# A change to a kernel

A Trainium2 kernel in Tile for eight cores. Each change is traced through the code before it is run; then its result is given, and at the end why.

## The inputs

From the reference program:

~~~python
kernel_name = 'mk_seq_preln_d1_jaxref_r8_8ba3ef'
~~~

The reference program's inputs, by name, type and shape, before any split over the cores:

~~~text
L0_attn_x: bfloat16 [4, 1024, 128]
L0_attn_Wq: bfloat16 [128, 128]
L0_attn_bq: bfloat16 [128]
L0_attn_Wk: bfloat16 [128, 128]
L0_attn_bk: bfloat16 [128]
L0_attn_Wv: bfloat16 [128, 128]
L0_attn_bv: bfloat16 [128]
L0_attn_Wo: bfloat16 [128, 128]
L0_attn_bo: bfloat16 [128]
L0_ffn_Wg: bfloat16 [128, 8]
L0_ffn_Ws1: bfloat16 [128, 256]
L0_ffn_Ws3: bfloat16 [128, 256]
L0_ffn_Ws2: bfloat16 [256, 128]
L0_ffn_We1: bfloat16 [8, 128, 256]
L0_ffn_We3: bfloat16 [8, 128, 256]
L0_ffn_We2: bfloat16 [8, 256, 128]
~~~

## The kernel

This version passes the check below.

~~~python
from contextlib import ExitStack
import ml_dtypes
import numpy as np
from concourse import bass, mybir
BF = mybir.dt.bfloat16
FH = mybir.dt.float16
F32 = mybir.dt.float32
ACT = mybir.ActivationFunctionType
ALU = mybir.AluOpType
ENG = mybir.EngineType
EPS = 1e-5
H, NS = 16, 4
MASKED = -60000.0
SCALE = 1.0 / float(np.sqrt(8.0))
def input_shard_spec():
    return {"L0_attn_x": (("core_a", "core_b"), None, None)}
def kernel(tc, ins, outs):
    nc = tc.nc
    out = outs[0]
    x = ins["L0_attn_x"]
    par = nc.gpsimd.partition_id() & 1
    par_pe = {}
    k = np.arange(128)[:, None]
    i = np.arange(64)[None, :]
    masks = np.stack([np.where(k <= 2 * i + p, 0.0, MASKED) for p in range(2)], 0).astype(np.float16)
    mask_d = nc.inline_tensor(masks, name="causal_masks")
    hm = np.zeros((128, H, 128), np.float16)
    for h in range(H):
        hm[8 * h : 8 * h + 8, h, :] = 1.0
    hm_d = nc.inline_tensor(hm, name="head_masks")
    eyes = np.stack([np.eye(128, dtype=ml_dtypes.bfloat16).view(np.float16), np.eye(128, dtype=np.float16)], 1)
    id_d = nc.inline_tensor(eyes, name="idents_bf_fh")
    sel = np.zeros((8, 8, 128), np.float16)
    for e in range(8):
        sel[e, e, :] = 1.0
    sel_d = nc.inline_tensor(sel, name="expert_sel")
    with ExitStack() as st:
        cp = st.enter_context(tc.sbuf_pool(name="const", bufs=1))
        wk = st.enter_context(tc.sbuf_pool(name="work", bufs=2))
        pp = st.enter_context(tc.sbuf_pool(name="probs", bufs=8))
        sm = st.enter_context(tc.sbuf_pool(name="small", bufs=4))
        psS = st.enter_context(tc.psum_pool(name="psS", bufs=2))
        psA = st.enter_context(tc.psum_pool(name="psA", bufs=1))
        tl = st.enter_context(tc.sbuf_pool(name="tail", bufs=8))
        x4 = st.enter_context(tc.sbuf_pool(name="x2", bufs=NS))
        psH = st.enter_context(tc.psum_pool(name="psH", bufs=2))
        x_sb = cp.tile([128, 8, 128], BF, name="x_sb")
        xv = x[0].rearrange("(s p) d -> p s d", p=128)
        idents = cp.tile([128, 2, 128], FH, name="idents")
        ident, idh = idents[:, 0, :].bitcast(BF), idents[:, 1, :]
        wraw = cp.tile([128, 4, 128], BF, name="wraw")
        bqk = cp.tile([128, 2], BF, name="bqk")
        hmask = cp.tile([128, H, 128], FH, name="hmask")
        bvo = cp.tile([128, 2, 128], BF, name="bvo")
        cmask = cp.tile([128, 64], FH, name="cmask")
        xq = cp.tile([128, NS, 128], BF, name="xq")
        wg = cp.tile([128, 8], BF, name="wg")
        esel = cp.tile([8, 8, 128], FH, name="esel")
        w1 = cp.tile([128, 9, 256], BF, name="w1")
        w3 = cp.tile([128, 9, 256], BF, name="w3")
        w2 = cp.tile([128, 9, 2, 128], BF, name="w2")
        def attn_in(nm):
            return ins["L0_attn_" + nm]
        def ffn_in(nm):
            return ins["L0_ffn_" + nm]
        nc.sync.dma_start(out=x_sb[:, 0:2, :], in_=xv[:, 0:2, :])
        nc.scalar.dma_start(out=idents[:], in_=id_d[:, :, :])
        nc.sync.dma_start(out=wraw[:, 0, :], in_=attn_in("Wq")[:, :])
        nc.scalar.dma_start(out=wraw[:, 1, :], in_=attn_in("Wk")[:, :])
        nc.sync.dma_start(out=hmask[:, 0:8, :], in_=hm_d[:, 0:8, :])
        nc.sync.dma_start(out=bqk[:, 0:1], in_=attn_in("bq")[:, None])
        nc.sync.dma_start(out=bqk[:, 1:2], in_=attn_in("bk")[:, None])
        nc.gpsimd.dma_start(out=cmask[:], in_=mask_d[bass.ds(par, 1), :, :].rearrange("o k i -> (o k) i"))
        nc.sync.dma_start(out=x_sb[:, 2:4, :], in_=xv[:, 2:4, :])
        nc.sync.dma_start(out=wraw[:, 2, :], in_=attn_in("Wv")[:, :])
        nc.sync.dma_start(out=bvo[:, 0, :], in_=attn_in("bv")[None, :].to_broadcast([128, 128]))
        nc.sync.dma_start(out=hmask[:, 8:16, :], in_=hm_d[:, 8:16, :])
        nc.sync.dma_start(out=x_sb[:, 4:8, :], in_=xv[:, 4:8, :])
        nc.sync.dma_start(out=wraw[:, 3, :], in_=attn_in("Wo")[:, :])
        nc.sync.dma_start(out=bvo[:, 1, :], in_=attn_in("bo")[None, :].to_broadcast([128, 128]))
        nc.gpsimd.dma_start(
            out=xq[:], in_=x[0].rearrange("(j p t) d -> p j t d", p=128, t=2)[:, :, bass.ds(par, 1), :].rearrange("p j t d -> p j (t d)")
        )
        nc.sync.dma_start(out=wg[:], in_=ffn_in("Wg")[:, :])
        nc.sync.dma_start(out=esel[:], in_=sel_d[:, :, :])
        nc.sync.dma_start(out=w1[:, 8, :], in_=ffn_in("Ws1")[:, :])
        nc.sync.dma_start(out=w3[:, 8, :], in_=ffn_in("Ws3")[:, :])
        nc.sync.dma_start(out=w2[:, 8], in_=ffn_in("Ws2").rearrange("(c f) d -> f c d", f=128))
        nc.sync.dma_start(out=w1[:, 0:8, :], in_=ffn_in("We1").rearrange("e d f -> d e f"))
        nc.sync.dma_start(out=w3[:, 0:8, :], in_=ffn_in("We3").rearrange("e d f -> d e f"))
        for c in range(2):
            nc.sync.dma_start(out=w2[:, 0:8, c, :], in_=ffn_in("We2").rearrange("e (c f) d -> c f e d", f=128)[c])
        nhalf = cp.tile([128, 8], F32, name="nhalf")
        vaug = cp.tile([128, 8, H, 9], BF, name="vaug")
        bqkf = cp.tile([128, 2], F32, name="bqkf")
        idf = cp.tile([128, 128], F32, name="idf")
        wT = cp.tile([128, 3, 128], BF, name="wT")
        woT = cp.tile([128, 128], F32, name="woT")
        epst = cp.tile([128, 1], F32, name="epst")
        xn = cp.tile([128, 8, 128], FH, name="xn")
        xT = cp.tile([128, 8, 128], FH, name="xT")
        kT = cp.tile([128, 8, 128], FH, name="kT")
        qm = [cp.tile([128, H, 128], FH, name=f"qm{j}") for j in range(NS)]
        mv = cp.tile([128, 8, 2], F32, name="mv")
        rstd = cp.tile([128, 8], F32, name="rstd")
        xb = cp.tile([128, NS, 128], F32, name="xb")
        osb = [cp.tile([128, 128], BF, name=f"osb{j}") for j in range(NS)]
        every = [cp.tile([128, 8, 128], BF, name=f"every{j}") for j in range(NS)]
        xTq = xT[:].rearrange("p s t -> p (s t)").rearrange("p (j i t) -> p j i t", j=NS, t=2)
        sched = tc.manual_schedule(engines={ENG.PE, ENG.Activation, ENG.DVE, ENG.Pool})
        st.enter_context(sched)
        qs = {}
        def bn(src, mvt):
            stt = sm.tile([128, 6], F32, name="bnst")
            nc.vector.bn_stats(stt[:], src)
            nc.vector.bn_aggr(mvt, stt[:])
        def p_stats(j):
            stt = sm.tile([128, 2, 6], F32, name="bnst2")
            for n in range(2):
                nc.vector.bn_stats(stt[:, n, :], x_sb[:, 2 * j + n, :])
            for n in range(2):
                nc.vector.bn_aggr(mv[:, 2 * j + n, :], stt[:, n, :])
        def p_rstd_pool(j):
            sl = slice(2 * j, 2 * j + 2)
            ve = sm.tile([128, 2], F32, name="ve")
            nc.vector.tensor_scalar_add(ve[:], mv[:, sl, 1], EPS)
            nc.gpsimd.tensor_tensor(rstd[:, sl], ve[:], nhalf[:, 0:2], ALU.pow)
        def p_xn(j, eng):
            for s in (2 * j, 2 * j + 1):
                eng.tensor_scalar(xn[:, s, :], x_sb[:, s, :], mv[:, s, 0:1], rstd[:, s : s + 1], ALU.subtract, ALU.mult)
        def p_xT_mm(j):
            pt = psH.tile([128, 2, 128], FH, tag="hg", name="pt")
            for s in (2 * j, 2 * j + 1):
                nc.tensor.transpose(pt[:, s - 2 * j, :], xn[:, s, :], idh)
            return pt
        def p_xT_cp(j, pt):
            nc.vector.tensor_copy(xT[:, 2 * j : 2 * j + 2, :], pt[:])
        def p_qk_mm(j):
            pk = psH.tile([128, 512], F32, tag="hg", name="pk")
            nc.tensor.matmul(pk[:, 0:128], wT[:, 0, :], xTq[:, j, :, bass.ds(par_pe[0], 1)], start=True, stop=True)
            nc.tensor.matmul(pk[:, 256:512], wT[:, 1, :], xT[:, 2 * j : 2 * j + 2, :], start=True, stop=True)
            return pk
        def p_qk_cp(j, pk):
            q = wk.tile([128, 128], FH, name="q")
            qs[j] = q
            nc.vector.tensor_scalar_add(q[:], pk[:, 0:128], bqkf[:, 0:1])
            kp = pk[:, 256:512].rearrange("p (s t) -> p s t", s=2)
            kt = kT[:, 2 * j : 2 * j + 2, :]
            if j < 2:
                nc.scalar.activation(kt, kp, ACT.Identity, bias=bqkf[:, 1:2])
            else:
                nc.vector.tensor_scalar_add(kt, kp, bqkf[:, 1:2])
        def p_qm(j, eng, h0, n):
            eng.tensor_tensor(qm[j][:, h0 : h0 + n, :], qs[j][:].unsqueeze(1).to_broadcast([128, n, 128]), hmask[:, h0 : h0 + n, :], ALU.mult)
        def p_v_mm(j):
            pv_ = psH.tile([128, 2, 128], F32, tag="hg", name="pvp")
            for s in (2 * j, 2 * j + 1):
                nc.tensor.matmul(pv_[:, s - 2 * j, :], xT[:, s, :], wT[:, 2, :], start=True, stop=True)
            return pv_
        def p_v_cp(j, pv_):
            for s in (2 * j, 2 * j + 1):
                nc.vector.tensor_tensor(
                    vaug[:, s, :, 0:8],
                    pv_[:, s - 2 * j, :].rearrange("p (h d) -> p h d", h=H),
                    bvo[:, 0, :].rearrange("p (h d) -> p h d", h=H),
                    ALU.add,
                )
        def p_wT_mm(n):
            pw = psH.tile([128, 128], BF, tag="hg", name="pw")
            nc.tensor.transpose(pw[:], wraw[:, n, :], ident)
            return pw
        def p_wT_cp(n, pw):
            nc.vector.tensor_copy(woT[:] if n == 3 else wT[:, n, :], pw[:])
        units = []
        for j in range(NS):
            order = [2 * j, 2 * j + 1] + list(range(2 * j))
            for kb in order:
                if kb == 2 * j + 1:
                    units.append((j, kb, list(range(16)), 64))
                else:
                    units.append((j, kb, list(range(8)), 0))
                    units.append((j, kb, list(range(8, 16)), 0))
        n_u = len(units)
        s_tiles, p_tiles, pv_t = {}, {}, {}
        last_of = {j: max(u for u in range(n_u) if units[u][0] == j) for j in range(NS)}
        pv_left = {j: sum(len(un[2]) for un in units if un[0] == j) for j in range(NS)}
        pv_first = {j: True for j in range(NS)}
        def e_qk(u):
            j, kb, heads, c0 = units[u]
            n = len(heads)
            s = psS.tile([128, 1024], F32, tag="S", name="S")
            s_tiles[u] = s
            for g in range(2):
                hs = heads[g * n // 2 : (g + 1) * n // 2]
                m = kb >= 2 * j
                nc.tensor.matmul(
                    s[:, 512 * g : 512 * (g + 1)], kT[:, kb, :], qm[j][:, hs[0] : hs[-1] + 1, c0:128], start=True, stop=not m
                )
                if m:
                    sv = s[:, 512 * g : 512 * (g + 1)].rearrange("p (h q) -> p h q", h=n // 2)[:, :, 0:64]
                    nc.tensor.matmul(sv, idh, cmask[:].unsqueeze(1).to_broadcast([128, n // 2, 64]), start=False, stop=True)
        def e_exp(u):
            j, kb, heads, c0 = units[u]
            n, w = len(heads), 128 - c0
            p = pp.tile([128, n, w], BF, tag="P", name="P")
            p_tiles[u] = p
            nc.scalar.activation(p[:], s_tiles.pop(u)[:].rearrange("p (h q) -> p h q", h=n), ACT.Exp, scale=SCALE)
        def e_pv(u):
            j, kb, heads, c0 = units[u]
            if j not in pv_t:
                pv_t[j] = psA.tile([128, H, 9], F32, tag="pv", name="pv")
            p = p_tiles.pop(u)
            for a, h in enumerate(heads):
                pv_left[j] -= 1
                nc.tensor.matmul(
                    pv_t[j][c0:128, h, :], p[:, a, :], vaug[:, kb, h, :], start=pv_first[j], stop=pv_left[j] == 0, skip_group_check=True
                )
                pv_first[j] = False
        x1s, x2Ts, ys = {}, {}, {}
        def misc(shape, dt, name):
            return psA.tile(shape, dt, tag="misc", name=name)
        attn = {}
        def normalise(j):
            pv = pv_t[j]
            rl = sm.tile([128, H], F32, name="rl")
            a = wk.tile([128, H, 8], F32, name="a")
            attn[j] = a
            return [
                lambda: nc.vector.reciprocal(rl[:], pv[:, :, 8]),
                lambda: nc.vector.tensor_tensor(a[:], pv[:, :, 0:8], rl[:].unsqueeze(2).to_broadcast([128, H, 8]), ALU.mult),
            ]
        def g_post(j):
            a = attn[j]
            aT = wk.tile([128, 128], F32, name="aT")
            pt = []
            def tr_a():
                pt.append(misc([128, 128], F32, "pat"))
                nc.tensor.transpose(pt[0][:], a[:].rearrange("p h d -> p (h d)"), idf[:])
            yield [tr_a, lambda: nc.vector.tensor_copy(aT[:], pt[0][:])]
            po = misc([128, 128], F32, "po")
            nc.tensor.matmul(po[:], aT[:], woT[:], start=True, stop=True)
            yield None
            x1 = tl.tile([128, 128], F32, tag="x1", name="x1")
            x1s[j] = x1
            mv2 = sm.tile([128, 2], F32, name="mv2")
            stt = sm.tile([128, 6], F32, name="bnst")
            ve = sm.tile([128, 1], F32, name="ve2")
            yield [
                lambda: nc.vector.tensor_tensor(x1[:], po[:], xb[:, j, :], ALU.add),
                lambda: nc.vector.bn_stats(stt[:], x1[:]),
                lambda: nc.vector.bn_aggr(mv2[:], stt[:]),
                lambda: nc.vector.tensor_scalar_add(ve[:], mv2[:, 1:2], EPS),
            ]
            r2 = sm.tile([128, 1], F32, name="r2")
            nc.gpsimd.tensor_tensor(r2[:], ve[:], nhalf[:, 0:1], ALU.pow)
            yield None
            xn2 = wk.tile([128, 128], FH, name="xn2")
            x2T = x4.tile([128, 9, 128], FH, tag="x2T", name="x2T")
            x2Ts[j] = x2T
            pt2 = []
            def tr_x():
                pt2.append(misc([128, 128], FH, "pt2"))
                nc.tensor.transpose(pt2[0][:], xn2[:], idh)
            yield [
                lambda: nc.vector.tensor_scalar(xn2[:], x1[:], mv2[:, 0:1], r2[:], ALU.subtract, ALU.mult),
                tr_x,
                lambda: nc.vector.tensor_copy(x2T[:, 8, :], pt2[0][:]),
            ]
            pg = misc([128, 8], F32, "pg")
            pgs[j] = pg
            nc.tensor.matmul(pg[:], x2T[:, 8, :], wg[:], start=True, stop=True)
            yield None
        pgs, ths = {}, {}
        def e_gate(j):
            ths[j] = sm.tile([128, 8], F32, name="th")
            nc.scalar.activation(ths[j][:], pgs.pop(j)[:], ACT.Tanh, scale=0.5)
        def topk(th, dt):
            g = sm.tile([128, 8], F32, name="g")
            m8 = sm.tile([128, 8], F32, name="m8")
            den = sm.tile([128, 1], F32, name="den")
            rest = sm.tile([128, 8], F32, name="rest")
            rden = sm.tile([128, 1], F32, name="rden")
            seln = sm.tile([128, 8], F32, name="seln")
            wgt = sm.tile([128, 8], dt, name="wgt")
            return wgt, [
                lambda: nc.vector.tensor_scalar(g[:], th[:], 0.5, 0.5, ALU.mult, ALU.add),
                lambda: nc.vector.max(m8[:], g[:]),
                lambda: nc.vector.memset(m8[:, 2:8], -1.0),
                lambda: nc.vector.tensor_tensor(den[:], m8[:, 0:1], m8[:, 1:2], ALU.add),
                lambda: nc.vector.match_replace(rest[:], m8[:], g[:], 0.0),
                lambda: nc.vector.reciprocal(rden[:], den[:]),
                lambda: nc.vector.tensor_tensor(seln[:], g[:], rest[:], ALU.subtract),
                lambda: nc.vector.tensor_scalar(wgt[:], seln[:], rden[:], None, ALU.mult),
            ]
        def g_route(j):
            wgt, ops = topk(ths[j], FH)
            yield ops[:4]
            yield None
            yield ops[4:]
            pwt = misc([8, 128], FH, "pwt")
            nc.tensor.transpose(pwt[:], wgt[:], idh)
            yield None
            wgT = sm.tile([8, 128], FH, name="wgT")
            yield [lambda: nc.vector.tensor_copy(wgT[:], pwt[:])]
            x2T = x2Ts[j]
            for c in range(2):
                pb = misc([128, 4, 128], F32, "pb")
                for e in range(4):
                    nc.tensor.matmul(pb[:, e, :], esel[:, 4 * c + e, :], wgT[:], start=True, stop=True)
                yield None
                yield [
                    lambda pb=pb, c=c: nc.vector.tensor_tensor(
                        x2T[:, 4 * c : 4 * c + 4, :], pb[:], x2T[:, 8, :].unsqueeze(1).to_broadcast([128, 4, 128]), ALU.mult
                    )
                ]
            yield None
        def mm_h(o, j, e):
            for f in range(2):
                nc.tensor.matmul(o[:, f, :], w1[:, e, 128 * f : 128 * f + 128], x2Ts[j][:, 8, :], start=True, stop=True)
        def mm_g(o, j, e):
            for f in range(2):
                nc.tensor.matmul(o[:, f, :], w3[:, e, 128 * f : 128 * f + 128], x2Ts[j][:, e, :], start=True, stop=True)
        def mm_y(j, b, e, first, last):
            for f in range(2):
                nc.tensor.matmul(ys[j][:], b[:, f, :], w2[:, e, f, :], start=first and f == 0, stop=last and f == 1)
        prods = {}
        def wide_h(s, j, es):
            for n, e in enumerate(es):
                mm_h(s[:, n], j, e)
        def wide_g(s, j, es):
            for n, e in enumerate(es):
                mm_g(s[:, n], j, e)
        def wide_silu(h, es):
            a = tl.tile([128, len(es), 2, 128], BF, tag="tsilu", name="tsilu")
            nc.scalar.activation(a[:], h[:, 0 : len(es)], ACT.Silu)
            return a
        def wide_prod(a, g, j, es, k):
            b = tl.tile([128, len(es), 2, 128], BF, tag="tprod", name="tprod")
            nc.vector.scalar_tensor_tensor(b[:], a[:], k, g[:, 0 : len(es)], ALU.mult, ALU.mult)
            for n, e in enumerate(es):
                prods[j, e] = b[:, n]
        JOBS = ((8,), (0, 1), (2, 3), (4, 5), (6, 7))
        def phase2():
            jobs = [(j, es) for j in range(NS) for es in JOBS]
            post = g_post(NS - 1)
            route = None
            def post_dve():
                nonlocal route
                if pgs:
                    e_gate(NS - 1)
                    route = g_route(NS - 1)
                for op in next(route or post, None) or ():
                    op()
            def post_pe():
                next(route or post, None)
            def e_y(j, es):
                if es == JOBS[0]:
                    ys[j] = psA.tile([128, 128], F32, tag="misc" if j == 2 else "pv", name="y")
                for e in es:
                    mm_y(j, prods[j, e], e, e == 8, e == 7)
                if es == JOBS[-1]:
                    nc.vector.scalar_tensor_tensor(osb[j][:], ys[j][:], 1.0 / 3.0, x1s[j][:], ALU.mult, ALU.add)
                    send(j)
            for op in normalise(NS - 1):
                op()
            for n, (j, es) in enumerate(jobs):
                if n % 3 < 2:
                    s = psS.tile([128, 2, 2, 2, 128], F32, tag="S", name="hgw")
                    h, g = s[:, 0], s[:, 1]
                else:
                    h, g = [psH.tile([128, 2, 2, 128], F32, tag="hg", name="hgw2")[:] for _ in range(2)]
                wide_h(h, j, es)
                wide_g(g, j, es)
                a = wide_silu(h, es)
                if n >= 2:
                    e_y(*jobs[n - 2])
                post_dve()
                post_pe()
                wide_prod(a, g, j, es, 1.0)
            for n in (2, 1):
                e_y(*jobs[-n])
        ov = out.rearrange("b (j p t) d -> j p b t d", j=NS, t=2)
        def send(j):
            inc = cc.remote_dma_broadcast_einops(every[j][:], osb[j][:], remote_sem=cc.sems[j], repeat="R p f -> S p R f")
            cc.wait_inc(cc.sems[j], inc, acquire=[every[j][:]])
            nc.sync.dma_start(out=ov[j], in_=every[j][:].rearrange("p (b t) d -> p b t d", t=2))
        cc = st.enter_context(tc.collective(replica_groups=[list(range(8))], shared_outs=[e[:] for e in every], sems=NS))
        warm = cp.tile([128, 512], FH, name="warm")
        nc.vector.memset(warm[:], 0.0)
        nc.vector.memset(epst[:], EPS)
        nc.gpsimd.memset(nhalf[:], -0.5)
        nc.gpsimd.memset(vaug[:, :, :, 8:9], 1.0)
        nc.gpsimd.tensor_copy(idf[:], ident)
        wps = psA.tile([128, 512], F32, tag="misc", name="wps")
        def warm_up(n, w=512):
            for _ in range(n):
                nc.tensor.matmul(wps[:, 0:w], warm[:, 0:128], warm[:, 0:w], start=True, stop=True)
        warm_up(4)
        par_pe[0] = nc.tensor.partition_id() & 1
        warm_up(1)
        p_stats(0)
        sd = sm.tile([128, 2], F32, name="sd")
        nc.scalar.activation(sd[:], mv[:, 0:2, 1], ACT.Sqrt, bias=epst[:])
        nc.vector.reciprocal(rstd[:, 0:2], sd[:])
        pw = psH.tile([128, 2, 128], BF, tag="hg", name="pwqk")
        for n in range(2):
            nc.tensor.transpose(pw[:, n, :], wraw[:, n, :], ident)
            warm_up(3, 128)
        nc.scalar.copy(wT[:, 0:2, :], pw[:])
        nc.scalar.preload_act_table(ACT.Exp)
        p_xn(0, nc.vector)
        pt = p_xT_mm(0)
        warm_up(4, 128)
        p_xT_cp(0, pt)
        p_stats(1)
        p_rstd_pool(1)
        nc.vector.tensor_copy(bqkf[:], bqk[:])
        pk = p_qk_mm(0)
        warm_up(4)
        p_qk_cp(0, pk)
        p_qm(0, nc.vector, 0, 4)
        p_qm(0, nc.vector, 4, 4)
        e_qk(0)
        p_xn(1, nc.vector)
        pt = p_xT_mm(1)
        p_qm(0, nc.vector, 8, 8)
        e_qk(1)
        p_xT_cp(1, pt)
        pk = p_qk_mm(1)
        e_exp(0)
        e_exp(1)
        p_qk_cp(1, pk)
        e_qk(2)
        pw = p_wT_mm(2)
        p_qm(1, nc.vector, 0, 4)
        p_qm(1, nc.vector, 4, 4)
        p_wT_cp(2, pw)
        def g_prologue():
            yield [lambda: p_stats(2), lambda: p_rstd_pool(2)]
            pvp0 = p_v_mm(0)
            yield None
            yield [lambda: p_v_cp(0, pvp0), lambda: p_qm(1, nc.vector, 8, 8)]
            pw = p_wT_mm(3)
            yield None
            nc.gpsimd.tensor_tensor(xb[:], xq[:], bvo[:, 1, :].unsqueeze(1).to_broadcast([128, NS, 128]), ALU.add)
            yield [lambda: p_xn(2, nc.vector), lambda: p_wT_cp(3, pw)]
            pvp1 = p_v_mm(1)
            pt2 = p_xT_mm(2)
            yield None
            yield [lambda: p_xT_cp(2, pt2), lambda: p_v_cp(1, pvp1)]
            pk2 = p_qk_mm(2)
            yield None
            yield [lambda: p_qk_cp(2, pk2), lambda: p_stats(3), lambda: p_rstd_pool(3)]
            pvp2 = p_v_mm(2)
            yield None
            p_qm(2, nc.gpsimd, 0, 4)
            yield [lambda: p_v_cp(2, pvp2)]
            yield None
            p_qm(2, nc.gpsimd, 4, 4)
            yield [lambda: p_xn(3, nc.vector)]
            yield None
            p_qm(2, nc.gpsimd, 8, 4)
            yield []
            pt3 = p_xT_mm(3)
            yield None
            p_qm(2, nc.gpsimd, 12, 4)
            yield [lambda: p_xT_cp(3, pt3)]
            yield None
            yield []
            pk3 = p_qk_mm(3)
            yield None
            yield [lambda: p_qk_cp(3, pk3)]
            yield None
            p_qm(3, nc.gpsimd, 0, 4)
            yield []
            pvp3 = p_v_mm(3)
            yield None
            yield [lambda: p_v_cp(3, pvp3)]
            for g in range(4, H, 4):
                p_qm(3, nc.gpsimd, g, 4)
                yield None
                yield []
            yield None
        def g_slot_post(j):
            yield from g_post(j)
            yield from g_route(j)
        def resume(queue):
            while queue:
                r = next(queue[0], "end")
                if r != "end":
                    return r
                queue.pop(0)
            return None
        def weave(streams):
            streams = [list(x) for x in streams if x]
            while streams:
                for x in streams:
                    x.pop(0)()
                streams = [x for x in streams if x]
        pros, posts = [g_prologue()], []
        pend_pv, phase, fin = [], "dve", []
        for u in range(n_u):
            if u > 1:
                e_exp(u)
            for j in list(pgs):
                e_gate(j)
            if 3 <= u + 1 < n_u:
                e_qk(u + 1)
            fresh = any(w >= 0 and units[w][0] != units[u][0] for w in (u - 1, u - 2))
            pend_pv.append((u + (3 if fresh else 2 if u < 8 else 1), u))
            streams = [normalise(j) for j in fin]
            posts.extend(g_slot_post(j) for j in fin)
            fin = []
            for dl, v in sorted(pend_pv):
                if dl <= u:
                    e_pv(v)
                    pend_pv.remove((dl, v))
                    if pv_left[units[v][0]] == 0 and units[v][0] < NS - 1:
                        fin.append(units[v][0])
            if phase == "dve" and posts:
                streams.append(resume(posts))
                phase = "pe" if posts else "dve"
            streams = [[f for x in streams if x for f in x], resume(pros)]
            weave(streams)
            if phase == "pe":
                resume(posts)
                phase = "dve"
            resume(pros)
        nc.scalar.preload_act_table_set("silu_and_others")
        for dl, v in sorted(pend_pv):
            e_pv(v)
        assert not posts
        phase2()
~~~

## The check

Each version is built for the chip and then run in the instruction-level simulator with its race detector on. The run must end, and the outputs must be finite and agree with the reference within bounds. A version can fail by a data race, a semaphore race, a deadlock, NaN or inf, wrong values, a read of memory that it has not written, or a refusal by the build. The simulator fills memory that was never written with NaN and refuses most reads of bytes that still belong to an earlier tile. Tile gives a tile its slot at its first write; tiles of one tag take their slots in the order in which the code first writes them, while other ready work may be reordered; a deadlock over slots is found when the kernel is built.

## Change 1, to the kernel above

~~~diff
--- before.py
+++ after.py
@@ -231,12 +231,12 @@
             ]
         def g_post(j):
             a = attn[j]
+            yield []
+            pt = misc([128, 128], F32, "pat")
+            nc.tensor.transpose(pt[:], a[:].rearrange("p h d -> p (h d)"), idf[:])
+            yield None
             aT = wk.tile([128, 128], F32, name="aT")
-            pt = []
-            def tr_a():
-                pt.append(misc([128, 128], F32, "pat"))
-                nc.tensor.transpose(pt[0][:], a[:].rearrange("p h d -> p (h d)"), idf[:])
-            yield [tr_a, lambda: nc.vector.tensor_copy(aT[:], pt[0][:])]
+            yield [lambda: nc.vector.tensor_copy(aT[:], pt[:])]
             po = misc([128, 128], F32, "po")
             nc.tensor.matmul(po[:], aT[:], woT[:], start=True, stop=True)
             yield None
@@ -257,15 +257,11 @@
             xn2 = wk.tile([128, 128], FH, name="xn2")
             x2T = x4.tile([128, 9, 128], FH, tag="x2T", name="x2T")
             x2Ts[j] = x2T
-            pt2 = []
-            def tr_x():
-                pt2.append(misc([128, 128], FH, "pt2"))
-                nc.tensor.transpose(pt2[0][:], xn2[:], idh)
-            yield [
-                lambda: nc.vector.tensor_scalar(xn2[:], x1[:], mv2[:, 0:1], r2[:], ALU.subtract, ALU.mult),
-                tr_x,
-                lambda: nc.vector.tensor_copy(x2T[:, 8, :], pt2[0][:]),
-            ]
+            yield [lambda: nc.vector.tensor_scalar(xn2[:], x1[:], mv2[:, 0:1], r2[:], ALU.subtract, ALU.mult)]
+            pt2 = misc([128, 128], FH, "pt2")
+            nc.tensor.transpose(pt2[:], xn2[:], idh)
+            yield None
+            yield [lambda: nc.vector.tensor_copy(x2T[:, 8, :], pt2[:])]
             pg = misc([128, 8], F32, "pg")
             pgs[j] = pg
             nc.tensor.matmul(pg[:], x2T[:, 8, :], wg[:], start=True, stop=True)
@@ -293,6 +289,8 @@
                 lambda: nc.vector.tensor_scalar(wgt[:], seln[:], rden[:], None, ALU.mult),
             ]
         def g_route(j):
+            yield []
+            yield None
             wgt, ops = topk(ths[j], FH)
             yield ops[:4]
             yield None
@@ -342,20 +340,10 @@
         JOBS = ((8,), (0, 1), (2, 3), (4, 5), (6, 7))
         def phase2():
             jobs = [(j, es) for j in range(NS) for es in JOBS]
-            post = g_post(NS - 1)
-            route = None
-            def post_dve():
-                nonlocal route
-                if pgs:
-                    e_gate(NS - 1)
-                    route = g_route(NS - 1)
-                for op in next(route or post, None) or ():
-                    op()
-            def post_pe():
-                next(route or post, None)
+            posts.append(g_slot_post(NS - 1))
             def e_y(j, es):
                 if es == JOBS[0]:
-                    ys[j] = psA.tile([128, 128], F32, tag="misc" if j == 2 else "pv", name="y")
+                    ys[j] = psA.tile([128, 128], F32, tag="pv", name="y")
                 for e in es:
                     mm_y(j, prods[j, e], e, e == 8, e == 7)
                 if es == JOBS[-1]:
@@ -363,20 +351,32 @@
                     send(j)
             for op in normalise(NS - 1):
                 op()
+            prev = None
             for n, (j, es) in enumerate(jobs):
                 if n % 3 < 2:
                     s = psS.tile([128, 2, 2, 2, 128], F32, tag="S", name="hgw")
                     h, g = s[:, 0], s[:, 1]
                 else:
                     h, g = [psH.tile([128, 2, 2, 128], F32, tag="hg", name="hgw2")[:] for _ in range(2)]
+                if state["posts"] == "pe" and posts:
+                    resume(posts)
+                    state["posts"] = "dve"
+                for i in list(pgs):
+                    e_gate(i)
                 wide_h(h, j, es)
                 wide_g(g, j, es)
                 a = wide_silu(h, es)
                 if n >= 2:
                     e_y(*jobs[n - 2])
-                post_dve()
-                post_pe()
-                wide_prod(a, g, j, es, 1.0)
+                if posts:
+                    for op in resume(posts) or ():
+                        op()
+                    state["posts"] = "pe"
+                if prev:
+                    wide_prod(*prev)
+                prev = (a, g, j, es, 1.0)
+            assert not posts
+            wide_prod(*prev)
             for n in (2, 1):
                 e_y(*jobs[-n])
         ov = out.rearrange("b (j p t) d -> j p b t d", j=NS, t=2)
@@ -435,44 +435,40 @@
         p_qm(1, nc.vector, 0, 4)
         p_qm(1, nc.vector, 4, 4)
         p_wT_cp(2, pw)
+        pvp = p_v_mm(0)
+        p_qm(1, nc.vector, 8, 8)
+        p_stats(2)
+        p_rstd_pool(2)
+        p_v_cp(0, pvp)
+        p_xn(2, nc.vector)
         def g_prologue():
-            yield [lambda: p_stats(2), lambda: p_rstd_pool(2)]
-            pvp0 = p_v_mm(0)
-            yield None
-            yield [lambda: p_v_cp(0, pvp0), lambda: p_qm(1, nc.vector, 8, 8)]
+            yield []
+            pt2 = p_xT_mm(2)
             pw = p_wT_mm(3)
             yield None
             nc.gpsimd.tensor_tensor(xb[:], xq[:], bvo[:, 1, :].unsqueeze(1).to_broadcast([128, NS, 128]), ALU.add)
-            yield [lambda: p_xn(2, nc.vector), lambda: p_wT_cp(3, pw)]
+            yield [lambda: p_xT_cp(2, pt2), lambda: p_wT_cp(3, pw)]
+            pk2 = p_qk_mm(2)
             pvp1 = p_v_mm(1)
-            pt2 = p_xT_mm(2)
-            yield None
-            yield [lambda: p_xT_cp(2, pt2), lambda: p_v_cp(1, pvp1)]
-            pk2 = p_qk_mm(2)
-            yield None
-            yield [lambda: p_qk_cp(2, pk2), lambda: p_stats(3), lambda: p_rstd_pool(3)]
+            yield None
+            yield [lambda: p_qk_cp(2, pk2), lambda: p_v_cp(1, pvp1)]
+            p_qm(2, nc.gpsimd, 0, 4)
             pvp2 = p_v_mm(2)
             yield None
-            p_qm(2, nc.gpsimd, 0, 4)
-            yield [lambda: p_v_cp(2, pvp2)]
-            yield None
             p_qm(2, nc.gpsimd, 4, 4)
+            yield [lambda: p_v_cp(2, pvp2), lambda: p_stats(3)]
+            p_rstd_pool(3)
+            yield None
+            p_qm(2, nc.gpsimd, 8, 4)
             yield [lambda: p_xn(3, nc.vector)]
-            yield None
-            p_qm(2, nc.gpsimd, 8, 4)
-            yield []
             pt3 = p_xT_mm(3)
             yield None
             p_qm(2, nc.gpsimd, 12, 4)
             yield [lambda: p_xT_cp(3, pt3)]
-            yield None
-            yield []
             pk3 = p_qk_mm(3)
             yield None
             yield [lambda: p_qk_cp(3, pk3)]
-            yield None
             p_qm(3, nc.gpsimd, 0, 4)
-            yield []
             pvp3 = p_v_mm(3)
             yield None
             yield [lambda: p_v_cp(3, pvp3)]
@@ -498,36 +494,44 @@
                     x.pop(0)()
                 streams = [x for x in streams if x]
         pros, posts = [g_prologue()], []
-        pend_pv, phase, fin = [], "dve", []
+        pend_pv, fin = [], []
+        state = {"pros": "dve", "posts": "dve"}
+        def pe_phase(name, queue):
+            if state[name] == "pe" and queue:
+                resume(queue)
+                state[name] = "dve"
+                return []
+            if queue:
+                r = resume(queue)
+                if queue:
+                    state[name] = "pe"
+                return r or []
+            return []
         for u in range(n_u):
+            for j in list(pgs):
+                e_gate(j)
             if u > 1:
                 e_exp(u)
-            for j in list(pgs):
-                e_gate(j)
             if 3 <= u + 1 < n_u:
                 e_qk(u + 1)
-            fresh = any(w >= 0 and units[w][0] != units[u][0] for w in (u - 1, u - 2))
-            pend_pv.append((u + (3 if fresh else 2 if u < 8 else 1), u))
             streams = [normalise(j) for j in fin]
             posts.extend(g_slot_post(j) for j in fin)
             fin = []
+            post_ops = pe_phase("posts", posts)
+            if state["posts"] == "dve" and posts:
+                post_ops = pe_phase("posts", posts)
+            weave([pe_phase("pros", pros)])
+            weave([[f for x in streams for f in x]])
+            weave([post_ops])
+            fresh = any(w >= 0 and units[w][0] != units[u][0] for w in (u - 1, u - 2))
+            pend_pv.append((u + (3 if fresh else 2 if u < 8 else 1), u))
             for dl, v in sorted(pend_pv):
                 if dl <= u:
                     e_pv(v)
                     pend_pv.remove((dl, v))
                     if pv_left[units[v][0]] == 0 and units[v][0] < NS - 1:
                         fin.append(units[v][0])
-            if phase == "dve" and posts:
-                streams.append(resume(posts))
-                phase = "pe" if posts else "dve"
-            streams = [[f for x in streams if x for f in x], resume(pros)]
-            weave(streams)
-            if phase == "pe":
-                resume(posts)
-                phase = "dve"
-            resume(pros)
         nc.scalar.preload_act_table_set("silu_and_others")
         for dl, v in sorted(pend_pv):
             e_pv(v)
-        assert not posts
         phase2()
~~~

### Trace

1. Diff inventory, in order.
   - g_post: the `pat` transpose moves from a DVE lambda to a PE phase, with a leading `yield []` (tag misc).
   - g_post: `pt2` is split the same way (tags misc, x2T).
   - g_route: one empty pair is put in front.
   - phase2: `posts` and `state` are used in place of the local generator, y for j=2 moves from misc to pv, and `wide_prod` is deferred by one job (psS, psH, tprod).
   - Before the loop: v_mm(0), qm(1,8,8), stats(2), rstd(2), v_cp(0) and xn(2) are hoisted.
   - g_prologue: re-cut into fewer phases (psH, qm[2], qm[3], kT, vaug).
   - Main loop: `pe_phase` replaces the two resumes, e_pv moves to the end, and e_gate goes before e_exp.

2. g_post. `a = attn[j]` needs normalise(j) to have been called. In iteration u, `streams = [normalise(j) for j in fin]` runs before the posts phase, so `attn[j]` exists. The first phase yields `[]`, and the transpose of `a` is issued in the next iteration, after the weave has run the normalise ops. Order holds.

3. g_route and the gate. pg is written in the fifth PE phase. `pe_phase("posts")` is then called again in the same iteration, which only reaches the new `yield []`. The next iteration starts with `e_gate(j)`, which sets ths[j], and only then does a later DVE phase call `topk(ths[j], FH)`. The empty pair closes that question.

4. Pace of posts. One PE phase and one DVE phase run per iteration, because of the second call under `if state["posts"] == "dve" and posts`. g_slot_post has 5+6=11 pairs. For j=2 the last unit is 20 (counted in step 7), its e_pv is due at 21, and its post begins at 22 and ends about 33, inside 36 iterations. In phase2, j=3 takes n=0..11, while its x2T is first read at n=15. `assert not posts` holds.

5. phase2 slots. The psS tile of n=3 needs n=0 released, and wide_prod(0) is issued at n=1. The psH pair of n=5 needs n=2's product, issued at n=3. e_y(jobs[n-2]) needs the product of n-2, issued at n-1. After the loop, `wide_prod(*prev)` precedes the last two e_y. Tag pv (bufs=1): normalise(3) reads pv_t[3] before y of j=0 is first written at n=2, and each osb read comes before the next y. No slot cycle is seen.

6. Hoisted code. `pvp = p_v_mm(0)` comes after `p_wT_cp(2, pw)`, so wT[:,2] is written. p_xn(2) follows stats(2) and the Pool pow. vaug chunk 0 is ready before unit 0's e_pv at u=2. psH tiles: pwqk, pt, pk and so on each have their copy in the code before their slot is wanted again.

7. Unit numbering.
   - j=0: kb 0 gives two units and kb 1 gives one, so 0..2.
   - j=1: order [2,3,0,1] gives 2+1+2+2=7, so 3..9.
   - j=2: order [4,5,0,1,2,3] starts at 10. Unit 10 = (2,4,heads 0-7), unit 11 = (2,4,heads 8-15), unit 12 = (2,5,all). It has 11 units, 10..20.
   - j=3: 21..35, n_u=36.

8. Pace of pros. The loop has one `weave([pe_phase("pros", pros)])` per iteration. In `pe_phase`, state "pe" resumes once and returns `[]`; state "dve" resumes once and returns the ops. So exactly one yield is consumed per iteration. The earlier loop consumed two. Does the shorter g_prologue make up for that? By hand:
   - u=0: `yield []`.
   - u=1: xT_mm(2), wT_mm(3).
   - u=2: xb; xT_cp(2), wT_cp(3).
   - u=3: qk_mm(2), v_mm(1).
   - u=4: qk_cp(2), v_cp(1).
   - u=5: `p_qm(2, nc.gpsimd, 0, 4)`, v_mm(2).
   - u=6: `p_qm(2, nc.gpsimd, 4, 4)`; v_cp(2), stats(3).
   - u=7: rstd_pool(3).
   - u=8: `p_qm(2, nc.gpsimd, 8, 4)`; xn(3).
   - u=9: xT_mm(3).
   - u=10: `p_qm(2, nc.gpsimd, 12, 4)`; xT_cp(3).

9. Readers against that table. vaug chunk 1: unit 3 is fresh, so due at 6, and v_cp(1) is at u=4; it holds. kT block 4 is written at u=4 and first read by e_qk(10) at u=9; it holds. qm[2] heads 0-7: written at u=5 and 6, read at u=9; holds.

10. qm[2] heads 8-15. In iteration u=10, `e_qk(u + 1)` issues unit 11 near the top, before `weave([pe_phase("pros", pros)])`. With n=8, group g=1 takes hs = heads 12..15 and reads `qm[j][:, hs[0] : hs[-1] + 1, c0:128]` = qm[2][:, 12:16, :]. The only writer of those bytes is `p_qm(2, nc.gpsimd, 12, 4)`, reached later in the same iteration. Is there another writer? qm tiles are named const tiles (bufs=1), written only by p_qm, and no pre-loop line touches qm[2]. Nothing can order a later-coded write before this read: dependencies follow code order, so the Pool write becomes a write-after-read behind the matmul. PE therefore reads 4x128 fp16 per partition that were never written.

11. Is anything met earlier? Chunk 3: qk_mm(3) at u=11, qk_cp(3) at u=12, first qm(3) at u=13, the last well before e_qk(21) at u=20. Unit 12 reads all heads of qm[2] in iteration 11, after the write. The psH pairs of u=1 and u=3 have their copies at u=2 and u=4, so there is no slot deadlock. Engines are legal: the Pool ops touch SBUF only.

12. Weighing. One fault is certain on every schedule: the unit 11 matmul reads heads 12-15 of qm[2] one phase early. Those bytes hold the simulator's NaN fill, so NaN could be named instead, but the unwritten read is met first, at the matmul itself. The ordering is all tracked, so no race is expected. The forecast is a read of memory never written.

Verdict before the run: it reads memory that it has not written, or goes out of bounds (chance of passing: 4 in 100).

### Result

The version read memory that it had not written, or went out of bounds.

~~~text
concourse.bass_interp.WorkerFailure: Worker process crashed during simulation: 1 (exit code 1), 2 (exit code 1), 3 (exit code 1), 4 (exit code 1), 5 (exit code 1), 6 (exit code 1), 7 (exit code 1), 8 (exit code 1)
Worker 1 raised RuntimeError: Attempt to read data for sbuf tensor qm2_173 (id: 31) accessed memory that's uninitialized
(The other workers' errors are in this exception's `raised`, and on stderr.)
~~~

## Trying a fix

Steps 8 and 10 found this fault. The message's `qm2_173` is the named tile `qm[2]`, read in SBUF while uninitialized by unit 11 for heads 12-15. The missing write must be coded by iteration 9; moving it beside `p_xT_mm(3)` keeps the new phases and their pace.

~~~diff
--- before.py
+++ after.py
@@ -462,7 +462,7 @@
             p_qm(2, nc.gpsimd, 8, 4)
             yield [lambda: p_xn(3, nc.vector)]
+            p_qm(2, nc.gpsimd, 12, 4)
             pt3 = p_xT_mm(3)
             yield None
-            p_qm(2, nc.gpsimd, 12, 4)
             yield [lambda: p_xT_cp(3, pt3)]
             pk3 = p_qk_mm(3)
~~~

Heads 12-15 are now written in iteration 9, before `e_qk(11)` in iteration 10, and `qs[2]` still holds its tile. No slot or byte is added. The hidden risk is the serial posts queue: j=0 spans 5-16, j=1 16-27, j=2 starts at 27 and ends at n=2 of `phase2`, j=3 at n=13, before its x2T is read at n=15. `misc`, `pv`, `S` and `hg` readers still precede the next writers, so a pass is likely. Chance of passing: 89 in 100.

The patched version passed the check.

The run confirms that writing heads 12 to 15 of `qm[2]` at u=9, ahead of `e_qk(11)` at u=10, cures the fault; the patched version was not run on a chip. The patch only moves a Pool write one resume earlier, so that the unit 11 matmul now waits for it, and keeps the new phases. The margin is one trip; the write could also stand beside heads 8 to 11 at u=8.

## Why change 1 failed

The rule comes from the code: a read needs its write earlier in code order, because Tile builds its dependencies from that order. A write coded later becomes a write that waits for the read.

Two resumes per trip protected these lines in the passing kernel. They put the write of heads 12 to 15 in resume 17, at u=8.

A chip would be harmed too (not run): the four heads would be scored from stale SBUF bytes.

The trace in hindsight. The forecast was right, and by the real cause. Step 10 decided it, from the unit numbers of step 7 and the one-resume table of step 8; all three hold when recounted.

Step 4 is false in its trips, though its conclusion holds. `resume` works only on `queue[0]`, so the posts run one after another: j=0 starts at u=5, j=1 at u=16 and j=2 at u=27, not 22. The post of j=2 is still open when the 36 trips end. It finishes in phase2 at n=2, where j=3 starts. The post of j=3 ends at n=13, not 11, still before its x2T is read at n=15, and leaves `posts` empty for the assert.

Step 11 is loose in "well before": the last qm(3) write is at u=19, one trip before `e_qk(21)` and two before unit 22, which reads those heads.

Neither slip touches the cause. The failed version had been built, which already tested the `assert not posts` of step 4 and found no deadlock over the phase2 slots of step 5. The patched version keeps those lines and passed, so their conclusions stand under the check.

To carry over. When a change alters how many generator resumes a loop trip makes, or which resume holds a write or a read, recount for each tile slice the trip of its write and the trip of its first read, and within one trip compare the code order of the two.
